# A change to a kernel

A Trainium2 kernel in raw Bass. Each change is traced through the code before it is run; then its result is given, and at the end why.

## The inputs

From the reference program:

~~~python
kernel_name = 'mk_adaln_ffn_d2_seqx_r4_4a1fcb'
~~~

The reference program's inputs, by name, type and shape:

~~~text
x: float32 [16, 256, 256]
itok_B_0_2: int32 [16]
itok_B_0_30: int32 [16]
L0_cond_W1: float32 [256, 64]
L0_cond_b1: float32 [64]
L0_cond_v: float32 [64]
L0_ffn_wg: float32 [32, 256]
L0_ffn_w1: float32 [32, 256, 256]
L0_ffn_w2: float32 [32, 256, 256]
L0_ffn_w3: float32 [32, 256, 256]
L0_ffn_sw1: float32 [256, 256]
L0_ffn_sw2: float32 [256, 256]
L0_ffn_sw3: float32 [256, 256]
L1_cond_W: float32 [32, 256, 256]
L1_cond_b: float32 [32, 256]
L1_ffn_ln1_g: float32 [256]
L1_ffn_ln1_b: float32 [256]
L1_ffn_Wqkv: float32 [256, 768]
L1_ffn_Wproj: float32 [256, 256]
L1_ffn_ln2_g: float32 [256]
L1_ffn_ln2_b: float32 [256]
L1_ffn_Wgate: float32 [256, 8]
L1_ffn_W1: float32 [8, 256, 1024]
L1_ffn_b1: float32 [8, 1024]
L1_ffn_W2: float32 [8, 1024, 256]
L1_ffn_b2: float32 [8, 256]
~~~

## The kernel

This version passes the check below. Parts that the changes do not touch are left out, as marked.

~~~python
from contextlib import ExitStack
import numpy as np
import concourse.bass as bass
from concourse import mybir
F32 = mybir.dt.float32
BF16 = mybir.dt.bfloat16
F32R = mybir.dt.float32r
I32 = mybir.dt.int32
U32 = mybir.dt.uint32
ALU = mybir.AluOpType
ACT = mybir.ActivationFunctionType
AX = mybir.AxisListType
P = 128
B, T, D = 16, 256, 256
N = B * T
NT = N // P
TB = T // P
DC = D // P
A0 = 64
E0, K0, G0, KG0 = 32, 4, 8, 4
CAP0 = int(1.25 * N * K0 / E0)
S0 = E0 * CAP0
# ... lines 23 to 26 left out
H, HD = 16, 16
HP = 32
HG = P // HP
NG = H // HG
EPS = 1e-5
NEG = -1e30
class Mark:
    def __init__(self, sem, value):
        self.sem, self.value = sem, value
class Queue:
    def __init__(self, new_sem, name):
        self.new_sem, self.name = new_sem, name
        self.steps, self.seen, self.last = [], {}, None
    def stage(self, what):
        self.sem, self.count = self.new_sem(f"{self.name}_{what}"), 0
    def wait(self, *marks):
        for m in marks:
            if m is not None and self.seen.get(id(m.sem), 0) < m.value:
                self.seen[id(m.sem)] = m.value
                self.steps.append(lambda e, m=m: e.wait_ge(m.sem, m.value))
    def run(self, fn, *marks):
        self.wait(*marks)
        self.steps.append(fn)
    def mark(self, fn, *marks):
        self.wait(*marks)
        self.count += 1
        self.last = Mark(self.sem, self.count)
        self.steps.append(lambda e, s=self.sem: fn(e).then_inc(s, 1))
        return self.last
    def chain(self, fn, *marks):
        return self.mark(fn, self.last, *marks)
    def play(self, engine):
        for step in self.steps:
            step(engine)
class Lane:
    def __init__(self, sem):
        self.sem, self.count = sem, 0
    def dma(self, queue, fn, *marks):
        queue.wait(*marks)
        self.count += 16
        queue.steps.append(lambda e: fn(e).then_inc(self.sem, 16))
        return Mark(self.sem, self.count)
def wide(ap, axis, shape):
    return ap.unsqueeze(axis).broadcast_to(shape)
def shape_constants():
    p = np.arange(P)
    ident = np.eye(P, dtype=np.float32)
    before = (p[:, None] < p[None, :]).astype(np.float32)
# ... lines 75 to 87 left out
    small = np.concatenate([
        np.tile(np.arange(G0), (P, 1)), np.tile(np.arange(E0), (P, 1)),
        np.tile(np.arange(E0) * CAP0 - S0, (P, 1)), np.tile(np.arange(E1) * CAP1 - S1, (P, 1)),
# ... lines 91 to 98 left out
def bass_adaln_ffn(nc, io, out, debug=None):
    ctx = ExitStack()
    with ctx:
        return _build(nc, ctx, io, out, debug)
def _build(nc, ctx, io, out, debug):
    def sem(name):
        return ctx.enter_context(nc.semaphore(name))
    def lanes(name, n):
        return [Lane(sem(f"{name}{i}")) for i in range(n)]
    def sb(name, shape, dt=F32, scope=ctx):
        return scope.enter_context(nc.sbuf_tensor(name, shape, dt))
    pe, act, dve, pool, sp = (Queue(sem, n) for n in ("pe", "act", "dve", "pool", "sp"))
    engines = [pe, act, dve, pool]
    def stage(name):
        for q in engines:
            q.stage(name)
    def meet(*queues):
        ends = [q.last for q in queues]
        for q in queues:
            q.wait(*ends)
    stage("pool0")
    PS = ctx.enter_context(nc.psum_tensor("banks", [P, 8, 512], F32))
    pooled = nc.dram_tensor("pooled", (N, D), F32, kind="Internal").ap()
    table0 = nc.dram_tensor("table0", (S0, 1), U32, kind="Internal").ap()
    done0 = nc.dram_tensor("done0", (S0 + 1, D), F32, kind="Internal").ap()
    normed = nc.dram_tensor("normed", (N + 1, D), F32, kind="Internal").ap()
    table1 = nc.dram_tensor("table1", (S1, 2), F32, kind="Internal").ap()
    X = sb("X", [P, NT, D])
    BIG = sb("BIG", [P, DC * N])
    XFT = BIG[:, :].rearrange("p (c n) -> p c n", c=DC)
    ident = sb("ident", [P, P])
    before = sb("before", [P, P])
# ... lines 131 to 136 left out
    heads = small[:, G0 + 2 * E0 + E1 + DC:]
    w_pick0 = sb("w_pick0", [P, NT, K0])
    slot0 = sb("slot0", [P, NT, K0], U32)
    pair1 = sb("pair1", [P, NT, K1, 2])
    w_pick1 = pair1[:, :, :, 1]
# ... lines 142 to 154 left out
    def load_x(q, w):
        x_ready[q] = x_in[q].dma(sp, lambda e: e.dma_start(
            X[:, q * 8:q * 8 + w, :], x_v[:, q * 8:q * 8 + w, :]))
# ... lines 158 to 186 left out
    NXF = 4
    xf_out = lanes("xf_out", NXF)
    XF = sb("XF", [P, NXF, TB, D], scope=s)
# ... lines 190 to 224 left out
    M = {}
    def transposes(bank, src, waits):
        for c in range(DC):
            for t in range(TB):
                fn = lambda e, c=c, t=t: e.transpose(PS[:, bank, c * T + t * P:c * T + (t + 1) * P],
                                                     src(t)[:, c * P:(c + 1) * P], ident[:, :])
                if c == DC - 1 and t == TB - 1:
                    return pe.mark(fn, *waits)
                pe.run(fn, *waits)
    def bank2(bank, n=T):
        return PS[:, bank, :].rearrange("p (a n) -> p a n", n=n)
    def p_transpose(b):
        m = transposes(0, lambda t: X[:, TB * b + t, :], [c_base, x_ready[b // 4], M.get(("xT", b - 1))])
        M["xT", b] = act.mark(lambda e: e.activation(xT[:, b % 2, :, :], bank2(0), ACT.Copy), m, M.get(("hid", b - 2)))
    def p_hidden(b):
        for c in range(DC):
            fn = lambda e, c=c: e.matmul(PS[0:A0, 1, 0:T], w1c[:, c, :], xT[:, b % 2, c, :], start=(c == 0), stop=(c == DC - 1))
            if c < DC - 1:
                pe.run(fn, M["xT", b], M.get(("aT", b - 1)), c_cond)
        M["hid", b] = m = pe.mark(fn)
        M["aT", b] = act.mark(lambda e: e.activation(aT[:, b % 2, :], PS[0:A0, 1, 0:T], ACT.Tanh, bias=b1c[:, 0:1]),
                              m, c_cond, M.get(("sc", b - 2)))
    def p_mask(b):
        i = b % 2
        dve.mark(lambda e: e.scalar_tensor_tensor(mask[:, i, :, :], poolc[:, 1, :, :], kind[:, 0, b:b + 1],
                                                  poolc[:, 0, :, :], ALU.mult, ALU.add), M.get(("msc", b - 2)))
        M["mask", b] = dve.chain(lambda e: e.scalar_tensor_tensor(mask[:, i, :, :], poolc[:, 2, :, :], kind[:, 1, b:b + 1],
                                                                  mask[:, i, :, :], ALU.mult, ALU.add))
    def p_scores(b):
        i = b % 2
        M["sc", b] = m = pe.mark(lambda e: e.matmul(PS[:, 2, 0:T], vb[:, :], aT[:, i, :], start=True, stop=True),
                                 M["aT", b], m_vb, M.get(("msc", b - 1)))
        M["msc", b] = dve.mark(lambda e: e.tensor_tensor(msc[:, i, :, :], mask[:, i, :, :], wide(PS[:, 2, 0:T], 1, [P, TB, T]),
                                                         ALU.add), m, M["mask", b], M.get(("exp", b - 2)))
        m = dve.chain(lambda e: e.tensor_reduce(nmax[:, i, :], msc[:, i, :, :], AX.X, ALU.max, negate=True))
        for c in range(TB):
            m2 = act.mark(lambda e, c=c: e.activation(pr[:, i, c, :], msc[:, i, c, :], ACT.Exp, bias=nmax[:, i, c:c + 1],
                                                      accum_out=psum_[:, i, c:c + 1]), m, M.get(("prT_pe", b - 2)),
                          M.get(("pinv", b - 2)))
        M["exp", b] = m2
# ... lines 265 to 293 left out
    def p_turn_back(b):
        m = transposes(5, lambda t: XF[:, b % NXF, t, :], [M["XF", b], M.get(("XFT", b - 1))])
        M["XFT_pe", b] = m
        M["XFT", b] = act.mark(lambda e: e.activation(XFT[:, :, b * T:(b + 1) * T], bank2(5), ACT.Copy), m)
    R = 4
    class Router:
# ... lines 300 to 315 left out
        def choose(self, g, logits, m_logits):
# ... lines 317 to 324 left out
            if self.groups:
                G = self.groups
# ... lines 327 to 339 left out
                SG = [P, R, G, E // G]
# ... lines 341 to 364 left out
        def rank(self, g, bank):
# ... lines 366 to 381 left out
            M["slot" + self.tag, g] = dve.chain(lambda e: e.tensor_scalar(
                self.slots[:, t0:t0 + R, :], self.sf[:, :, :], float(self.cap * E), None, ALU.add))
    router0 = Router(region, "0", E0, K0, G0, CAP0, base0, w_pick0, slot0)
    GB = R // TB
    scat0 = Lane(sem("scat0"))
# ... lines 387 to 399 left out
    def p_dispatch(b):
        if b % GB != GB - 1:
            return
        g = b // GB
        router0.rank(g, 7)
        for bb in range(b - GB + 1, b + 1):
            for t in range(TB):
                for k in range(K0):
                    M["scat0"] = scat0.dma(pool, lambda e, bb=bb, t=t, k=k: e.indirect_dma_start(
                        table0, bass.IndirectOffsetOnAxis(ap=slot0[:, TB * bb + t, k:k + 1], axis=0),
                        token[:, TB * bb + t:TB * bb + t + 1].bitcast(U32), None, bounds_check=S0 - 1, oob_is_err=False),
                        M["slot0", g], filled0, c_base)
# ... lines 412 to 429 left out
    NXE = 3
    CH = 512
    NCH = N // CH
# ... lines 433 to 442 left out
    def split(hi, lo, x, hi_marks, lo_marks=()):
        m_hi = act.mark(lambda e: e.activation(hi, x, ACT.Copy), *hi_marks)
        m_lo = dve.mark(lambda e: e.tensor_tensor(lo, x, hi.bitcast(F32), ALU.subtract), m_hi, *lo_marks)
        return m_hi, m_lo
    def product(o, a, b, start, stop, marked, *waits):
        for k, (i, j) in enumerate(((0, 0), (0, 1), (1, 0))):
            fn = lambda e, k=k, i=i, j=j: e.matmul(o, a[i], b[j], start=start and k == 0, stop=stop and k == 2,
                                                   skip_group_check=True)
            if marked and k == 2:
                return pe.mark(fn)
            pe.run(fn, *waits)
    parts = [(0, k) for k in range(NCH)] + [(n + 1, 0) for n in range(E0)]
    NPT = len(parts)
    W0, U, Dn = {}, {}, {}
    def load_w0(j):
        names = ("L0_ffn_sw1", "L0_ffn_sw3", "L0_ffn_sw2") if j == 0 else ("L0_ffn_w1", "L0_ffn_w3", "L0_ffn_w2")
        for i, name in enumerate(names):
            src = io[name] if j == 0 else io[name][j - 1]
            W0[j] = w_in[j % NW0].dma(sp, lambda e, i=i, src=src: e.dma_start(
                w0[:, j % NW0, i, :].rearrange("p (c f) -> p c f", c=DC), src.rearrange("(c p) f -> p c f", p=P)),
                *[M.get(("w_split", j - NW0, q)) for q in range(3)])
    def split_w(j, i):
        if j > E0:
            return
        flat = lambda t: t[:, j % 2, i, :, :].rearrange("p c f -> p (c f)")
        free = Dn.get(j - 2) if i == 2 else U.get(j - 2)
        _, M["w_split", j, i] = split(flat(hi_w), flat(lo_w), w0[:, j % NW0, i, :], [W0[j], free])
# ... lines 470 to 473 left out
    XE, O = {}, {}
    def load_xe(n):
        for i in range(NS0):
            XE[n] = xe_in[n % NXE].dma(pool, lambda e, i=i: e.indirect_dma_start(
                xe[:, n % NXE, i, :], None, pooled, bass.IndirectOffsetOnAxis(ap=idx0[:, n, i:i + 1], axis=0)),
                m_idx0, *all_stored, M.get(("turned", n - NXE)))
    TURN, OUT = 4, 6
    t_free, o_free, free_h, hidden_free = [None] * 2, [None] * 2, [None] * 2, [None] * 2
    def tokens_x(k):
        i = k % 2
        for c in range(DC):
            _, M["x", k, c] = split(
                hi_x[:, i, c * CH:(c + 1) * CH], lo_x[:, i, c * CH:(c + 1) * CH], XFT[:, c, k * CH:(k + 1) * CH],
                [M.get(("up", k - 2))])
# ... lines 488 to 506 left out
    def up_unit(pt, hc, q, w):
# ... lines 508 to 522 left out
        def finish():
            dst = (slice(None), pt % 2, hc, slice(q * w, (q + 1) * w))
            _, M["h", pt, hc, q] = split(hi_h[dst], lo_h[dst], hidden[:, i, 0:w],
                                                            [m2, M.get(("down", pt - 2))])
            hidden_free[i] = M["h", pt, hc, q]
        flush()
        waiting.append(finish)
        M["up", pt] = U[j] = m
    def flush():
        while waiting:
            waiting.pop(0)()
    def down_pair(pt, u):
        j = parts[pt][0]
        n_tiles = (CH if j == 0 else CAP0) // P
        tiles = range(2 * u, min(2 * u + 2, n_tiles))
        if not tiles:
            return
        bank = OUT + u % 2
        ready = [M.get(("h", pt, hc, q)) for hc in range(2) for q in range(2)]
        for i in tiles:
            for hc in range(2):
                m = product(PS[:, bank, (i % 2) * D:(i % 2 + 1) * D], [t[:, pt % 2, hc, i * P:(i + 1) * P] for t in (hi_h, lo_h)],
                            [t[:, j % 2, 2, hc, :] for t in (hi_w, lo_w)], hc == 0, hc == 1, i == tiles[-1] and hc == 1,
                            *ready, M["w_split", j, 2], o_free[u % 2])
        w = len(tiles)
        if j == 0:
            tt = parts[pt][1] * n_tiles + 2 * u
            o_free[u % 2] = dve.mark(lambda e: e.tensor_tensor(X[:, tt:tt + 2, :], X[:, tt:tt + 2, :], bank2(bank), ALU.add), m)
        else:
            n = j - 1
            o_free[u % 2] = M["res", n, u] = dve.mark(lambda e: e.tensor_copy(
                res[:, n % 2, 2 * u:2 * u + w, :], PS[:, bank, 0:w * D].rearrange("p (a n) -> p a n", n=D)), m, O.get(n - 2))
        M["down", pt] = Dn[j] = m
    def store_res(n):
        O[n] = res_out[n % 2].dma(sp, lambda e: e.dma_start(
            done0[n * CAP0:(n + 1) * CAP0, :].rearrange("(p s) d -> p s d", p=P), res[:, n % 2, :, :]),
            *[M["res", n, u] for u in range(3)])
    for i in range(3):
        split_w(0, i)
    load_w0(NW0)
    tokens_x(0)
    for n in range(2):
        load_xe(n)
    for pt in range(NPT + 1):
        if pt < NPT:
            j, k = parts[pt]
            if j:
                for h in range(4):
                    up_unit(pt, h // 2, h % 2, CAP0 // 2)
                    if h < 2:
                        split_w(j + 1, h)
                if j + 1 < E0:
                    load_xe(j + 1)
            else:
                for h in range(2):
                    up_unit(pt, h, 0, CH)
                    if k == NCH - 1:
                        split_w(1, h)
        flush_now = pt >= NPT - 1
        if flush_now:
            flush()
        nxt = pt + 1
        turning = nxt < NPT and parts[nxt][0] > 0
        if turning:
            turn_xe(parts[nxt][0] - 1, range(2))
        elif nxt < NPT:
            tokens_x(nxt)
        if pt > 0:
            down_pair(pt - 1, 0)
        if turning:
            turn_xe(parts[nxt][0] - 1, range(2, 3))
        if pt > 0:
            down_pair(pt - 1, 1)
            down_pair(pt - 1, 2)
            if parts[pt - 1][0]:
                store_res(parts[pt - 1][0] - 1)
        if pt < NPT and (j or k == NCH - 1):
            split_w(j + 1, 2)
            if j + 1 + NW0 <= E0:
                load_w0(j + 1 + NW0)
    all_done0 = [O[E0 - 2], O[E0 - 1]]
    layer0.close()
    stage("attn")
    meet(pe, act, dve, pool)
    region = ExitStack()
    ctx.enter_context(region)
    s = region
    ends = (pe.last, act.last, dve.last, pool.last)
    for q in (sp, pool, act, dve):
        q.wait(*ends, *all_done0)
    NGA = 2
    G0b = sb("G0b", [P, NGA, TB, K0, D], scope=s)
    WS = sb("WS", [P, 2, DC, D], scope=s)
    BS = sb("BS", [P, 2, D], scope=s)
    wqkv = sb("wqkv", [P, DC, 3 * D], scope=s)
    wproj = sb("wproj", [P, DC, D], scope=s)
    wgate = sb("wgate", [P, DC, E1], scope=s)
    lng = sb("lng", [P, 4, DC], scope=s)
    ropec = sb("ropec", [P, TB, 2, 2, HD // 2], scope=s)
    causal_f = sb("causal_f", [P, P], scope=s)
    causal = sb("causal", [P, HG, P], BF16, scope=s)
    ident_b = sb("ident_b", [P, P], BF16, scope=s)
    x1T = sb("x1T", [P, DC, T], scope=s)
    XC = sb("XC", [P, 3, TB, D], scope=s)
    st = sb("st", [P, 2, TB, 6], scope=s)
    mv = sb("mv", [P, 2, TB, 2], scope=s)
    ve = sb("ve", [P, 2, TB], scope=s)
    rs = sb("rs", [P, 2, TB], scope=s)
    xn = sb("xn", [P, TB, D], scope=s)
    hT1 = sb("hT1", [P, DC, T], scope=s)
    NP_ = 4
    QK = sb("QK", [P, TB, 2, H, NP_, HD], F32R, s)
    VP = sb("VP", [P, 2, TB, H, HP], scope=s)
    rm = sb("rm", [P, 2, 2, 2, H, HD], scope=s)
    HQ = P // (NP_ * HD)
    qT = sb("qT", [P, NG, HG // HQ, T], F32R, s)
    kT = sb("kT", [P, NG, HG // HQ, T], F32R, s)
    NPN = 2
    smax = sb("smax", [P, NPN, 2 * HG], scope=s)
    PN = sb("PN", [P, NPN, 3, 512], scope=s)
    PT = sb("PT", [P, NPN, 3, 512], scope=s)
    oT = sb("oT", [P, 2, NG, T], scope=s)
    rsum = sb("rsum", [P, TB, H], scope=s)
    at = sb("at", [P, TB, H, HD], scope=s)
    atT = sb("atT", [P, DC, T], scope=s)
    XR = sb("XR", [P, 2, TB, D], scope=s)
    NXN = 2
    XN2 = sb("XN2", [P, NXN, TB, D], scope=s)
    h2T = atT
    lgs = sb("lgs", [P, R * E1], scope=s)
    router1 = Router(region, "1", E1, K1, 0, CAP1, base1, w_pick1, slot1)
    gat0 = lanes("gat0_", NGA)
    ws_in = lanes("ws_in", 2)
    scat1 = Lane(sem("scat1"))
    xn_out = lanes("xn_out", NXN)
    base_out = Lane(sem("base_out"))
    attn_in = Lane(sem("attn_in"))
    out_v = out.rearrange("b (c p) d -> p (b c) d", p=P)
    for dst, src in ((causal_f[:, :], io["c_causal"]),
                     (wqkv[:, :, :], io["L1_ffn_WqkvT"].rearrange("(c p) f -> p c f", p=P)),
                     (wproj[:, :, :], io["L1_ffn_Wproj"].rearrange("(c p) f -> p c f", p=P)),
                     (wgate[:, :, :], io["L1_ffn_Wgate"].rearrange("(c p) f -> p c f", p=P)),
                     (lng[:, :, :], io["ln_cols"]), (ropec[:, :, :, :, :], io["c_rope"])):
        c_attn = attn_in.dma(sp, lambda e, d=dst, s_=src: e.dma_start(d, s_))
    W_all = io["L1_cond_W"].rearrange("c i o -> (c i) o")
    w1e_in = lanes("w1e_in", 2)
    W1E = {}
    def load_w1e(n, *marks):
        v = BIG[:, (n % 2) * N:(n % 2 + 1) * N]
        w1e_in[n % 2].dma(sp, lambda e: e.dma_start(v[:, 0:DC * F1].rearrange("p (c f) -> p c f", c=DC),
                                                    io["L1_ffn_W1"][n].rearrange("(c p) f -> p c f", p=P)), *marks)
        W1E[n] = w1e_in[n % 2].dma(sp, lambda e: e.dma_start(v[:, DC * F1:].rearrange("p (c f) -> p c f", f=D),
                                                             io["L1_ffn_W2"][n].rearrange("(c p) f -> p c f", p=P)))
    load_w1e(0)
    load_w1e(1)
    errands = []
    def run_errands(n):
        for _ in range(min(n, len(errands))):
            errands.pop(0)()
    def gather(b):
        def result(t, k):
            M["g0", b] = gat0[b % NGA].dma(pool, lambda e: e.indirect_dma_start(
                G0b[:, b % NGA, t, k, :], None, done0,
                bass.IndirectOffsetOnAxis(ap=slot0[:, TB * b + t, k:k + 1], axis=0)), M.get(("comb", b - NGA)), fill_end)
        def matrix(c):
            ws_in[b % 2].dma(pool, lambda e: e.indirect_dma_start(
                WS[:, b % 2, c, :], None, W_all, bass.IndirectOffsetOnAxis(ap=cat_row[:, b, c:c + 1], axis=0)),
                M.get(("xc_pe", b - 2)))
        def bias():
            M["ws", b] = ws_in[b % 2].dma(pool, lambda e: e.indirect_dma_start(
                BS[:, b % 2, :], None, io["L1_cond_b"], bass.IndirectOffsetOnAxis(ap=cat_id[:, b:b + 1], axis=0)),
                M.get(("xc", b - 2)))
        for t in range(TB):
            for k in range(K0):
                errands.append(lambda t=t, k=k: result(t, k))
        for c in range(DC):
            errands.append(lambda c=c: matrix(c))
        errands.append(bias)
    gather(0)
    run_errands(8)
    m_vp0 = pool.mark(lambda e: e.memset(VP[:, :, :, :, :], 0.0))
    m_vp0 = pool.mark(lambda e: e.memset(VP[:, :, :, :, HD:HD + 1], 1.0), m_vp0)
    run_errands(99)
    gather(1)
    run_errands(99)
    for j in range(HG):
        dve.mark(lambda e, j=j: e.tensor_copy(causal[:, j, :], causal_f[:, :]), c_attn)
    m_causal = dve.mark(lambda e: e.tensor_copy(ident_b[:, :], ident[:, :]))
    TBANK, OBANK, LBANK = 3, 5, 6
    light_free = [None, None]
    lcount = [0]
    def light():
        i = lcount[0] % 2
        lcount[0] += 1
        return i, LBANK + i, light_free[i]
    def combine(b, half=None):
        for t in range(TB) if half is None else (half,):
            tt = TB * b + t
            for k in range(K0):
                M["comb", b] = dve.chain(lambda e, t=t, k=k, tt=tt: e.scalar_tensor_tensor(
                    X[:, tt, :], G0b[:, b % NGA, t, k, :], w_pick0[:, tt, k:k + 1], X[:, tt, :], ALU.mult, ALU.add),
                    M["g0", b])
    def a_turn(b):
        i, bank, free = light()
        m = transposes(bank, lambda t: X[:, TB * b + t, :], [M["comb", b], free])
        light_free[i] = M["x1T", b] = act.mark(lambda e: e.activation(x1T[:, :, :], bank2(bank), ACT.Copy),
                                               m, M.get(("xc_pe", b - 1)))
    def tokens_by(bank, src, w, waits):
        for t in range(TB):
            for c in range(DC):
                fn = lambda e, t=t, c=c: e.matmul(PS[:, bank, t * D:(t + 1) * D], src[:, c, t * P:(t + 1) * P], w(c),
                                                  start=(c == 0), stop=(c == DC - 1))
                if t == TB - 1 and c == DC - 1:
                    return pe.mark(fn)
                pe.run(fn, *waits)
    pending = [[], []]
    def run_pending():
        pending.append([])
        for f in pending.pop(0):
            f()
    def norm(src, j, dst, dst_free, then):
        for t in range(TB):
            dve.mark(lambda e, t=t: e.bn_stats(st[:, j, t, :], src[:, t, :]), dve.last)
        for t in range(TB):
            dve.chain(lambda e, t=t: e.bn_aggr(mv[:, j, t, :], st[:, j, t, :]))
        m = dve.chain(lambda e: e.tensor_scalar(ve[:, j, :], mv[:, j, :, 1], EPS, None, ALU.add))
        m = pool.mark(lambda e: e.tensor_tensor(rs[:, j, :], ve[:, j, :], nhalf[:, :], ALU.pow), m, m_nhalf)
        def scale():
            for t in range(TB):
                m2 = dve.mark(lambda e, t=t: e.tensor_scalar(dst[:, t, :], src[:, t, :], mv[:, j, t, 0:1], rs[:, j, t:t + 1],
                                                             ALU.subtract, ALU.mult), m, *dst_free)
            then(m2)
        pending[-1].append(scale)
    def a_matrix(b):
        i, bank, free = light()
        M["xc_pe", b] = m = tokens_by(bank, x1T, lambda c: WS[:, b % 2, c, :], [M["x1T", b], M["ws", b], free])
        light_free[i] = M["xc", b] = dve.mark(lambda e: e.tensor_tensor(
            XC[:, b % 3, :, :], bank2(bank), wide(BS[:, b % 2, :], 1, [P, TB, D]), ALU.add), m, M.get(("xr", b - 3)))
        norm(XC[:, b % 3, :, :], 0, xn, [M.get(("xn_pe", b - 1))], lambda m: M.update({("xn", b): m}))
    def affine_turn(src, waits, j, dst, dst_free):
        i, bank, free = light()
        m = transposes(bank, src, [*waits, free])
        for c in range(DC):
            light_free[i] = act.mark(lambda e, c=c: e.activation(
                dst[:, c, :], PS[:, bank, c * T:(c + 1) * T], ACT.Identity,
                bias=lng[:, j + 1, c:c + 1], scale=lng[:, j, c:c + 1]), m, dst_free, c_attn)
        return m, light_free[i]
    def a_norm_turn(b):
        M["xn_pe", b], M["hT1", b] = affine_turn(lambda t: xn[:, t, :], [M["xn", b]], 0, hT1, M.get(("v_pe", b - 1)))
    def a_qk(b, t):
        i, bank, free = light()
        for c in range(DC):
            fn = lambda e, c=c: e.matmul(PS[:, bank, :], hT1[:, c, t * P:(t + 1) * P], wqkv[:, c, 0:2 * D],
                                         start=(c == 0), stop=(c == DC - 1))
            if c < DC - 1:
                pe.run(fn, M["hT1", b], free, c_attn)
        m = pe.mark(fn)
        halves = "p q (h a f) -> p q (h a) f"
        src = PS[:, bank, :].rearrange("p (q h f) -> p q h f", q=2, f=HD // 2)
        for cs in range(2):
            m1 = dve.mark(lambda e, cs=cs: e.tensor_tensor(
                rm[:, t, cs, :, :, :].rearrange("p q h (a f) -> p q (h a) f", a=2), src,
                wide(ropec[:, t, cs, :, :], 2, [P, 2, 2 * H, HD // 2]), ALU.mult), m, M.get(("qk_split", b - 1, t)), c_attn)
        light_free[i] = m1
        h8 = HD // 2
        dst = rm[:, t, 0, :, :, :]
        pool.mark(lambda e: e.tensor_tensor(dst[:, :, :, 0:h8], rm[:, t, 0, :, :, 0:h8], rm[:, t, 1, :, :, h8:], ALU.subtract),
                  m1)
        M["qk", b, t] = pool.mark(lambda e: e.tensor_tensor(
            dst[:, :, :, h8:], rm[:, t, 1, :, :, 0:h8], rm[:, t, 0, :, :, h8:], ALU.add))
    def a_split_qk(b, t):
        for q in range(2):
            x = wide(rm[:, t, 0, q, :, :], 2, [P, H, 2, HD])
            hi, lo = ((QK[:, t, q, :, 0::2, :], QK[:, t, q, :, 1::2, :]) if q == 0 else
                      (QK[:, t, q, :, 0:2, :], QK[:, t, q, :, 2:4, :]))
            _, M["qk_split", b, t] = split(hi, lo, x, [M["qk", b, t], M.get(("qk_pe", b - 1))])
    def a_v(b):
        i, bank, free = light()
        M["v_pe", b] = m = tokens_by(bank, hT1, lambda c: wqkv[:, c, 2 * D:3 * D], [M["hT1", b], free])
        light_free[i] = M["vp", b] = act.mark(lambda e: e.activation(
            VP[:, b % 2, :, :, 0:HD], PS[:, bank, :].rearrange("p (t h f) -> p t h f", t=TB, h=H), ACT.Copy), m,
            m_vp0, M.get(("pv", b - 2)))
    def a_turn_heads(b, q, g):
        i, bank, free = light()
        for x in range(HG // HQ):
            for t in range(TB):
                h0 = g * HG + x * HQ
                fn = lambda e, x=x, t=t, h0=h0: e.transpose(
                    PS[:, bank, x * T + t * P:x * T + (t + 1) * P],
                    QK[:, t, q, h0:h0 + HQ, :, :].rearrange("p h s f -> p (h s f)").bitcast(F32), ident[:, :])
                if not (x == HG // HQ - 1 and t == TB - 1):
                    pe.run(fn, M["qk_split", b, 0], M["qk_split", b, 1], free)
        M["qk_pe", b] = m = pe.mark(fn)
        if q == 0:
            light_free[i] = M["qT", b, g] = act.mark(lambda e: e.activation(
                qT[:, g, :, :], bank2(bank), ACT.Copy), m, M.get(("scores", b - 1, g)))
        else:
            light_free[i] = M["kT", b, g] = dve.mark(lambda e: e.tensor_copy(
                kT[:, g, :, :], bank2(bank)), m, M.get(("scores", b - 1, g)))
    s_free = [None] * 3
    def open_masked(b, g, part, o, mask):
        pe.run(lambda e: e.matmul(o, ident_b[:, :], mask, start=True, stop=False, skip_group_check=True),
               s_free[part], m_causal, M["qT", b, g], M["kT", b, g])
    def scores(b, g):
        slot = g % NPN
        rows_ = P // HQ
        head = lambda t_, j, c0, c1: t_[(j % HQ) * rows_:(j % HQ + 1) * rows_, g, j // HQ, c0:c1]
        marks = [None] * 3
        for r in range(HQ):
            open_masked(b, g, r, PS[:, r, :].rearrange("p (x h k) -> p x h k", x=2, h=2)[:, :, 1, :], causal[:, 0:2, :])
            for x in range(2):
                fn = lambda e, x=x, r=r: e.matmul(PS[:, r, x * T:(x + 1) * T], head(qT, r + 2 * x, P, T), head(kT, r + 2 * x, 0, T),
                                                  start=False, stop=True, skip_group_check=True)
                if x == 0:
                    pe.run(fn)
            marks[r] = pe.mark(fn)
            if r == 0:
                open_masked(b, g, 2, PS[:, 2, :].rearrange("p (x k) -> p x k", x=HG), causal[:, :, :])
            pe.wait(marks[2])
            for j in (r, r + 2):
                fn = lambda e, j=j: e.matmul(PS[:, 2, j * P:(j + 1) * P], head(qT, j, 0, P), head(kT, j, 0, P),
                                             start=False, stop=True, skip_group_check=True)
                if j == r:
                    pe.run(fn)
            marks[2] = pe.mark(fn)
        for part in range(3):
            heads_, col = (2, 2 * part) if part < 2 else (HG, HG)
            M["smax", b, g, part] = dve.mark(lambda e, part=part, col=col, heads_=heads_: e.tensor_reduce(
                smax[:, slot, col:col + heads_], PS[:, part, :].rearrange("p (x k) -> p x k", x=heads_), AX.X, ALU.max, negate=True),
                marks[part], M.get(("exp", slot)))
        M["scores", b, g] = pe.last
    def exponentials(b, g, part):
        slot = g % NPN
        heads_, width, col = (2, T, 2 * part) if part < 2 else (HG, P, HG)
        for x in range(heads_):
            s_free[part] = act.mark(lambda e, x=x: e.activation(
                PN[:, slot, part, x * width:(x + 1) * width], PS[:, part, x * width:(x + 1) * width], ACT.Exp,
                bias=smax[:, slot, col + x:col + x + 1]), M["smax", b, g, part], M.get(("turned_p", slot)))
        M["exp", slot] = M["exp", b, g] = s_free[part]
    t_free1 = [None, None]
    tcount = [0]
    def turn_p(b, g, part):
        slot = g % NPN
        i = tcount[0] % 2
        tcount[0] += 1
        bank = TBANK + i
        if part < 2:
            srcs = []
            for x in range(2):
                j = part + 2 * x
                srcs += [PN[:, slot, 2, j * P:(j + 1) * P], PN[:, slot, part, x * T:x * T + P]]
        else:
            srcs = [PN[:, slot, j % 2, (j // 2) * T + P:(j // 2 + 1) * T] for j in range(HG)]
        for k, src in enumerate(srcs):
            fn = lambda e, k=k, src=src: e.transpose(PS[:, bank, k * P:(k + 1) * P], src, ident[:, :])
            if k < HG - 1:
                pe.run(fn, M["exp", b, g], t_free1[i])
        m = pe.mark(fn)
        if part < 2:
            t_free1[i] = act.mark(lambda e: e.activation(PT[:, slot, part, :], PS[:, bank, :], ACT.Copy), m, M.get(("pv", slot)))
        else:
            t_free1[i] = dve.mark(lambda e: e.tensor_copy(PT[:, slot, part, :], PS[:, bank, :]), m, M.get(("pv", slot)))
        M["PT", b, g, part] = t_free1[i]
        M["turned_p", slot] = m
    o_free1 = [None]
    def values(b, g):
        slot = g % NPN
        for j in range(HG):
            hh = g * HG + j
            rows_ = slice(HP * j, HP * (j + 1))
            pe.run(lambda e, hh=hh, j=j, rows_=rows_: e.matmul(
                PS[rows_, OBANK, 0:T], VP[:, b % 2, 0, hh, :], PT[:, slot, j % 2, (j // 2) * T:(j // 2 + 1) * T],
                start=True, stop=False, skip_group_check=True), *[M["PT", b, g, q] for q in range(3)], o_free1[0], M["vp", b])
            fn = lambda e, hh=hh, j=j, rows_=rows_: e.matmul(
                PS[rows_, OBANK, P:T], VP[:, b % 2, 1, hh, :], PT[:, slot, 2, j * P:(j + 1) * P],
                start=False, stop=True, skip_group_check=True)
            if j < HG - 1:
                pe.run(fn)
        M["pv", b] = M["pv", slot] = m = pe.mark(fn)
        o_free1[0] = M["oT", b] = act.mark(lambda e: e.activation(oT[:, b % 2, g, :], PS[:, OBANK, 0:T], ACT.Copy), m, M.get(("o_pe", b - 2)))
    def a_outputs(b, t):
        i, bank, free = light()
        for g in range(NG):
            fn = lambda e, g=g: e.transpose(PS[:, bank, g * P:(g + 1) * P], oT[:, b % 2, g, t * P:(t + 1) * P], ident[:, :])
            if g < NG - 1:
                pe.run(fn, M["oT", b], free)
        M["o_pe", b] = m = pe.mark(fn)
        v = PS[:, bank, :].rearrange("p (h f) -> p h f", h=H)
        dve.mark(lambda e: e.reciprocal(rsum[:, t, :], v[:, :, HD]), m)
        light_free[i] = M["at", b] = dve.chain(lambda e: e.tensor_tensor(
            at[:, t, :, :], v[:, :, 0:HD], wide(rsum[:, t, :], 2, [P, H, HD]), ALU.mult), M.get(("at_pe", b - 1)))
    def a_out_turn(b):
        i, bank, free = light()
        M["at_pe", b] = m = transposes(bank, lambda t: at[:, t, :, :].rearrange("p h f -> p (h f)"), [M["at", b], free])
        light_free[i] = M["atT", b] = act.mark(lambda e: e.activation(atT[:, :, :], bank2(bank), ACT.Copy), m, M.get(("proj", b - 1)), M.get(("lg1", b - 1)))
    def a_proj(b):
        i, bank, free = light()
        M["proj", b] = m = tokens_by(bank, atT, lambda c: wproj[:, c, :], [M["atT", b], free])
        j = b % 2
        light_free[i] = M["xr", b] = dve.mark(lambda e: e.tensor_tensor(XR[:, j, :, :], bank2(bank), XC[:, b % 3, :, :], ALU.add),
                                              m, M.get(("base", b - 2)))
        def store(m2):
            M["xn2", b] = m2
            M["xn_out", b] = xn_out[b % NXN].dma(sp, lambda e: e.dma_start(
                normed[b * T:(b + 1) * T, :].rearrange("(c p) d -> p c d", p=P), XN2[:, b % NXN, :, :]), m2)
        norm(XR[:, j, :, :], 1, XN2[:, b % NXN, :, :], [M.get(("xn_out", b - NXN)), M.get(("xn2_pe", b - NXN))], store)
        M["base", b] = pool.mark(lambda e: e.tensor_tensor(X[:, TB * b:TB * b + TB, :], X[:, TB * b:TB * b + TB, :], XR[:, j, :, :], ALU.add),
                                 M["xr", b])
        M["base_out"] = base_out.dma(sp, lambda e: e.dma_start(out_v[:, TB * b:TB * b + TB, :], X[:, TB * b:TB * b + TB, :]), M["base", b])
    def a_gate_turn(b):
        M["xn2_pe", b], M["h2T", b] = affine_turn(lambda t: XN2[:, b % NXN, t, :], [M["xn2", b]], 2, h2T, M.get(("lg1", b - 1)))
    def a_gate(b):
        i, bank, free = light()
        for t in range(TB):
            for c in range(DC):
                fn = lambda e, t=t, c=c: e.matmul(PS[:, bank, t * E1:(t + 1) * E1], h2T[:, c, t * P:(t + 1) * P], wgate[:, c, :],
                                                  start=(c == 0), stop=(c == DC - 1))
                if not (t == TB - 1 and c == DC - 1):
                    pe.run(fn, M["h2T", b], free)
        M["lg1", b] = pe.mark(fn)
        half = (b % GB) * TB * E1
        light_free[i] = dve.mark(lambda e: e.tensor_copy(lgs[:, half:half + TB * E1], PS[:, bank, 0:TB * E1]), M["lg1", b], dve.last)
    def a_choose(b):
        if b % GB == GB - 1:
            router1.choose(b // GB, lgs[:, :].rearrange("p (r e) -> p r e", r=R), dve.last)
    def a_dispatch(b):
        if b % GB != GB - 1:
            return
        g = b // GB
        i, bank, free = light()
        pe.wait(free)
        router1.rank(g, bank)
        light_free[i] = M["slot1", g]
        def entry(tt, k):
            M["scat1"] = scat1.dma(pool, lambda e: e.indirect_dma_start(
                table1, bass.IndirectOffsetOnAxis(ap=slot1[:, tt, k:k + 1], axis=0),
                pair1[:, tt, k, :], None, bounds_check=S1 - 1, oob_is_err=False), M["slot1", g], M["w1", g], m_pair, filled1)
        for tt in range(g * R, (g + 1) * R):
            for k in range(K1):
                errands.append(lambda tt=tt, k=k: entry(tt, k))
    def light_stages(b, g, gap):
        run_pending()
        for f, off in PLAN[g, gap]:
            if 0 <= b + off < B and not (b < 0 and f is gather):
                f(b + off)
        run_errands(2)
    turn = lambda q, g: lambda b: a_turn_heads(b, q, g)
    turn = lambda q, g: lambda b: a_turn_heads(b, q, g)
    PLAN = {
        (0, 0): [(a_turn, 1), (turn(0, 1), 0)],
        (0, 1): [(a_gate_turn, -2)],
        (0, 2): [(a_matrix, 1), (turn(1, 1), 0)],
        (0, 3): [(a_gate, -2)],
        (1, 0): [(turn(0, 2), 0), (lambda b: combine(b, 0) if b > 1 else None, 2)],
        (1, 1): [(a_norm_turn, 1)],
        (1, 2): [(turn(1, 2), 0), (a_choose, -2)],
        (1, 3): [(lambda b: a_qk(b, 0), 1)],
        (2, 0): [(lambda b: a_outputs(b, 0), -1), (lambda b: a_outputs(b, 1), -1), (lambda b: combine(b, 1) if b > 1 else None, 2)],
        (2, 1): [(turn(0, 3), 0), (lambda b: a_qk(b, 1), 1)],
        (2, 2): [(turn(1, 3), 0), (a_out_turn, -1)],
        (2, 3): [(a_dispatch, -2), (a_v, 1)],
        (3, 0): [(lambda b: a_split_qk(b, 0), 1), (lambda b: a_split_qk(b, 1), 1), (a_proj, -1)],
        (3, 1): [],
        (3, 2): [(turn(0, 0), 1), (gather, 3)],
        (3, 3): [(turn(1, 0), 1)],
    }
    combine(0)
    combine(1)
    gather(2)
    for g in range(NG):
        for gap in range(4):
            light_stages(-1, g, gap)
    for b in range(B + 2):
        for g in range(NG):
            b1, g1 = (b, g - 1) if g >= 1 else (b - 1, g - 1 + NG)
            b2, g2 = (b, g - 2) if g >= 2 else (b - 1, g - 2 + NG)
            if b < B:
                scores(b, g)
            light_stages(b, g, 0)
            if b < B:
                exponentials(b, g, 0)
            if 0 <= b1 < B:
                turn_p(b1, g1, 0)
                turn_p(b1, g1, 1)
            if b < B:
                exponentials(b, g, 1)
            light_stages(b, g, 1)
            if 0 <= b1 < B:
                turn_p(b1, g1, 2)
            if b < B:
                exponentials(b, g, 2)
            light_stages(b, g, 2)
            if 0 <= b2 < B:
                values(b2, g2)
            light_stages(b, g, 3)
    run_errands(99)
    region.close()
    stage("experts1")
    meet(pe, act, dve, pool)
    region = ExitStack()
    ctx.enter_context(region)
    s = region
    ends = (pe.last, act.last, dve.last, pool.last)
    all_normed = [M["xn_out", b] for b in range(B - NXN, B)]
    for q in (sp, pool, act, dve):
        q.wait(*ends, *all_normed, M["base_out"])
    HS = 512
    NH = CAP1 // HS
    NS1 = HS // P
    FC = F1 // P
    tab = sb("tab", [P, E1, CAP1 // P, 2], scope=s)
    xe1 = X[:, 0:3 * NS1, :].rearrange("p (u i) d -> p u i d", u=3)
    res1 = X[:, 3 * NS1:6 * NS1, :].rearrange("p (u i) d -> p u i d", u=3)
    hi_w1, lo_w1 = (sb(n, [P, 2, 2 * DC * F1], F32R, s) for n in ("hi_w1", "lo_w1"))
    hi_x1, lo_x1 = (sb(n, [P, 2, DC, HS], F32R, s) for n in ("hi_x1", "lo_x1"))
    hi_h1, lo_h1 = (sb(n, [P, FC, HS], F32R, s) for n in ("hi_h1", "lo_h1"))
    x1 = sb("x1", [P, 2, HS], scope=s)
    NHF = 3
    hidden1 = sb("hidden1", [P, NHF, HS], scope=s)
    b1s = sb("b1s", [P, E1, FC], scope=s)
    b2s = sb("b2s", [P, 2, D], scope=s)
    lng1 = sb("lng1", [P, 4, DC], scope=s)
    xe1_in = lanes("xe1_in", 3)
    b2_in = lanes("b2_in", 2)
    res1_out = lanes("res1_out", 3)
    tab_in = Lane(sem("tab_in")).dma(sp, lambda e: e.dma_start(
        tab[:, :, :, :], table1.rearrange("(e p i) w -> p e i w", e=E1, p=P)), M["scat1"])
    e1_in = Lane(sem("e1_in"))
    e1_in.dma(sp, lambda e: e.dma_start(b1s[:, :, :], io["b1_cols"]))
    c_e1 = e1_in.dma(sp, lambda e: e.dma_start(lng1[:, :, :], io["ln_cols"]))
    units = [(n, h) for n in range(E1) for h in range(NH)]
    X1, B2, O1 = {}, {}, {}
    def who(n, h, i):
        return tab[:, n, h * NS1 + i, 0:1].bitcast(U32)
    def load1(u):
        n, h = units[u]
        for i in range(NS1):
            X1[u] = xe1_in[u % 3].dma(pool, lambda e, i=i: e.indirect_dma_start(
                xe1[:, u % 3, i, :], None, normed, bass.IndirectOffsetOnAxis(ap=who(n, h, i), axis=0)),
                tab_in, M.get(("t1", u - 3)), fill_end)
        if h == 0:
            B2[n] = b2_in[n % 2].dma(sp, lambda e: e.dma_start(b2s[:, n % 2, :], io["L1_ffn_b2"][n].partition_broadcast(P)),
                                     M.get(("r1", u - NH - 1)))
    NWQ = 8
    WQ = 2 * DC * F1 // NWQ
    def split_w1(n, k):
        if n >= E1:
            return
        cols = slice(k * WQ, (k + 1) * WQ)
        free = M.get(("u1", NH * (n - 1) - 1)) if k < NWQ // 2 else M.get(("d1", NH * (n - 1) - 1))
        _, M["w1_split", n] = split(hi_w1[:, n % 2, cols], lo_w1[:, n % 2, cols],
                                    BIG[:, (n % 2) * N + k * WQ:(n % 2) * N + (k + 1) * WQ], [W1E[n], free])
    tb_free, x1_free = [None, None], [None, None]
    def turn1(u):
        for c in range(DC):
            for i in range(NS1):
                fn = lambda e, c=c, i=i: e.transpose(PS[:, c, i * P:(i + 1) * P], xe1[:, u % 3, i, c * P:(c + 1) * P], ident[:, :])
                if i < NS1 - 1:
                    pe.run(fn, X1[u], tb_free[c])
            m = pe.mark(fn)
            tb_free[c] = dve.mark(lambda e, c=c: e.tensor_scalar(
                x1[:, c, :], PS[:, c, :], lng1[:, 2, c:c + 1], lng1[:, 3, c:c + 1], ALU.mult, ALU.add),
                m, c_e1, x1_free[c])
            _, M["x1eT", u, c] = split(hi_x1[:, u % 2, c, :], lo_x1[:, u % 2, c, :], x1[:, c, :],
                                       [tb_free[c], M.get(("u1", u - 2))])
            x1_free[c] = M["x1eT", u, c]
        M["t1", u] = m
    ub_free, hf_free = [None] * 3, [None] * NHF
    ub = [0]
    waiting1 = []
    def up1(u):
        n, h = units[u]
        for f in range(FC):
            k, hs = ub[0] % 3, ub[0] % NHF
            ub[0] += 1
            for c in range(DC):
                col = c * F1 + f * P
                m = product(PS[:, 2 + k, :], [t[:, n % 2, col:col + P] for t in (hi_w1, lo_w1)],
                            [t[:, u % 2, c, :] for t in (hi_x1, lo_x1)], c == 0, c == DC - 1, c == DC - 1,
                            M["w1_split", n], M["x1eT", u, 0], M["x1eT", u, 1], ub_free[k])
            ub_free[k] = mh = act.mark(lambda e, f=f, k=k, hs=hs: e.activation(
                hidden1[:, hs, :], PS[:, 2 + k, :], ACT.Gelu, bias=b1s[:, n, f:f + 1]), m, c_e1, hf_free[hs])
            def finish(f=f, hs=hs, mh=mh):
                _, M["h1", u, f] = split(hi_h1[:, f, :], lo_h1[:, f, :], hidden1[:, hs, :], [mh, M.get(("d1", u - 1))])
                hf_free[hs] = M["h1", u, f]
            if waiting1:
                waiting1.pop()()
            waiting1.append(finish)
            if f % 2:
                split_w1(n + 1, h * NWQ // 2 + f // 2)
        waiting1.pop()()
        M["u1", u] = m
    db_free = [None, None]
    def down1(u):
        n, h = units[u]
        for f in range(FC):
            for i in range(NS1):
                col = DC * F1 + f * D
                last = f == FC - 1 and i % 2 == 1
                m = product(PS[:, 5 + i // 2, (i % 2) * D:(i % 2 + 1) * D], [t[:, f, i * P:(i + 1) * P] for t in (hi_h1, lo_h1)],
                            [t[:, n % 2, col:col + D] for t in (hi_w1, lo_w1)], f == 0 and i % 2 == 0, last, last,
                            M["h1", u, f], db_free[i // 2])
                if last:
                    done(u, i // 2, m)
        M["d1", u] = m
    def done(u, q, m):
        n, h = units[u]
        db_free[q] = M["r1", u] = dve.mark(lambda e: e.tensor_tensor(
            res1[:, u % 3, 2 * q:2 * q + 2, :], bank2(5 + q), wide(b2s[:, n % 2, :], 1, [P, 2, D]), ALU.add),
            m, B2[n], O1.get(u - 3))
        for i in range(2 * q, 2 * q + 2):
            mg = dve.mark(lambda e, i=i: e.tensor_scalar(res1[:, u % 3, i, :], res1[:, u % 3, i, :],
                                                         tab[:, n, h * NS1 + i, 1:2], None, ALU.mult), M["r1", u])
            O1[u] = res1_out[u % 3].dma(pool, lambda e, i=i: e.indirect_dma_start(
                out_rows, bass.IndirectOffsetOnAxis(ap=who(n, h, i), axis=0), res1[:, u % 3, i, :], None,
                bounds_check=N - 1, oob_is_err=False, compute_op=ALU.add),
                mg, M["base_out"], *[O1.get(v) for v in range(u - 2 - h, u - h)])
    out_rows = out.rearrange("b t d -> (b t) d")
    load1(0)
    load1(1)
    for k in range(NWQ):
        split_w1(0, k)
    turn1(0)
    for u in range(len(units)):
        n, h = units[u]
        up1(u)
        if u + 1 < len(units):
            turn1(u + 1)
        if u + 2 < len(units):
            load1(u + 2)
        down1(u)
        if h == NH - 1 and n + 2 < E1:
            load_w1e(n + 2, M["w1_split", n])
    sp.wait(*[O1[u] for u in range(len(units) - 3, len(units))], M["base_out"], fill_end, filled0, filled1,
            *all_done0, *all_stored, *all_normed, M["scat0"], M["scat1"])
# ... lines 1158 to 1160 left out
    def _(e):
        sp.play(e)
    @block.gpsimd
    def _(e):
        pool.play(e)
    @block.tensor
    def _(e):
        pe.play(e)
    @block.scalar
    def _(e):
        act.play(e)
    @block.vector
    def _(e):
        dve.play(e)
# ... lines 1175 to 1188 left out
def kernel(**inputs):
    import concourse.bacc as _bacc
    from concourse.bass_utils import run_bass_kernel_spmd as _run
    nc = _bacc.Bacc("TRN2", target_bir_lowering=False, num_devices=1)
    arrays = lay_out(inputs)
    io = {k: nc.dram_tensor(f"in_{k}", v.shape, mybir.dt.from_np(v.dtype), kind="ExternalInput").ap() for k, v in arrays.items()}
    out = nc.dram_tensor("out_0", (B, T, D), F32, kind="ExternalOutput").ap()
    bass_adaln_ffn(nc, io, out)
    r = _run(nc, [{f"in_{k}": v for k, v in arrays.items()}], core_ids=[0])
    return r.results[0]["out_0"]
~~~

## The check

Each version is built for the chip and then run in the instruction-level simulator with its race detector on. The run must end, and the outputs must be finite and agree with the reference within bounds. A version can fail by a data race, a semaphore race, a deadlock, NaN or inf, wrong values, a read of memory that it has not written, or a refusal by the build. The simulator fills memory that was never written with NaN and refuses most reads of bytes that still belong to an earlier tile.

## Change 1, to the kernel above

~~~diff
--- before.py
+++ after.py
@@ -692,12 +692,8 @@
             M["ws", b] = ws_in[b % 2].dma(pool, lambda e: e.indirect_dma_start(
                 BS[:, b % 2, :], None, io["L1_cond_b"], bass.IndirectOffsetOnAxis(ap=cat_id[:, b:b + 1], axis=0)),
                 M.get(("xc", b - 2)))
-        for t in range(TB):
-            for k in range(K0):
-                errands.append(lambda t=t, k=k: result(t, k))
-        for c in range(DC):
-            errands.append(lambda c=c: matrix(c))
-        errands.append(bias)
+        errands[0:0] = [lambda t=t, k=k: result(t, k) for t in range(TB) for k in range(K0)] + [
+            lambda c=c: matrix(c) for c in range(DC)] + [bias]
     gather(0)
     run_errands(8)
     m_vp0 = pool.mark(lambda e: e.memset(VP[:, :, :, :, :], 0.0))
@@ -970,21 +966,21 @@
     turn = lambda q, g: lambda b: a_turn_heads(b, q, g)
     PLAN = {
         (0, 0): [(a_turn, 1), (turn(0, 1), 0)],
-        (0, 1): [(a_gate_turn, -2)],
-        (0, 2): [(a_matrix, 1), (turn(1, 1), 0)],
+        (0, 1): [(turn(1, 1), 0), (a_gate_turn, -2)],
+        (0, 2): [(a_matrix, 1)],
         (0, 3): [(a_gate, -2)],
         (1, 0): [(turn(0, 2), 0), (lambda b: combine(b, 0) if b > 1 else None, 2)],
-        (1, 1): [(a_norm_turn, 1)],
-        (1, 2): [(turn(1, 2), 0), (a_choose, -2)],
+        (1, 1): [(turn(1, 2), 0)],
+        (1, 2): [(a_norm_turn, 1), (a_choose, -2)],
         (1, 3): [(lambda b: a_qk(b, 0), 1)],
         (2, 0): [(lambda b: a_outputs(b, 0), -1), (lambda b: a_outputs(b, 1), -1), (lambda b: combine(b, 1) if b > 1 else None, 2)],
-        (2, 1): [(turn(0, 3), 0), (lambda b: a_qk(b, 1), 1)],
-        (2, 2): [(turn(1, 3), 0), (a_out_turn, -1)],
-        (2, 3): [(a_dispatch, -2), (a_v, 1)],
-        (3, 0): [(lambda b: a_split_qk(b, 0), 1), (lambda b: a_split_qk(b, 1), 1), (a_proj, -1)],
-        (3, 1): [],
-        (3, 2): [(turn(0, 0), 1), (gather, 3)],
-        (3, 3): [(turn(1, 0), 1)],
+        (2, 1): [(turn(0, 3), 0), (turn(1, 3), 0)],
+        (2, 2): [(lambda b: a_qk(b, 1), 1), (a_out_turn, -1)],
+        (2, 3): [(a_v, 1)],
+        (3, 0): [(a_proj, -1), (lambda b: a_split_qk(b, 0), 1), (lambda b: a_split_qk(b, 1), 1)],
+        (3, 1): [(a_dispatch, -2), (turn(0, 0), 1)],
+        (3, 2): [(turn(1, 0), 1), (gather, 3)],
+        (3, 3): [],
     }
     combine(0)
     combine(1)
~~~

### Trace

1. Hunks.
 - `gather`: its 11 closures (8 `result`, 2 `matrix`, 1 `bias`) go to the front of `errands` by `errands[0:0] = [...]`, not the back. Touched: `G0b`, `WS`, `BS`, lanes `gat0_`, `ws_in`, and when `scat1` entries are issued.
 - `PLAN`, groups 0 to 2: `turn(1,1)` moves to (0,1), ahead of `a_gate_turn`; `turn(1,2)` to (1,1); `a_norm_turn` to (1,2); `turn(1,3)` to (2,1); `a_qk(b,1)` to (2,2). Touched: `QK`, `kT`, `hT1`, `rm`, banks 6 and 7.
 - `PLAN`, group 3: `a_dispatch` goes from (2,3) to (3,1); `a_proj` is placed before the splits in (3,0); `turn(0,0)` goes to (3,1), `turn(1,0)` to (3,2); (3,3) becomes empty.

2. Closures first. Each lambda binds `t`, `k` or `c` by default argument and `errands` is mutated in place, so `run_errands` sees the same list. `gather(0)`, `run_errands(8)` issues the 8 results; the memsets follow; `run_errands(99)` takes the two matrices and the bias. `gather(1)` drains likewise. Their order inside one gather is the old one.

3. Does `gather(2)` capture missing marks? It is queued before warm-up. Gaps (0,0) to (0,3) at b=-1 issue results 0..7, whose free mark `("comb", 0)` exists from `combine(0)`. Gap (1,0) issues both matrices, reading `("xc_pe", 0)`, set by `a_matrix(0)` in (0,2). Gap (1,1) issues the bias with `("xc", 0)`. The reads and rewrites of `WS[:,0]` and `BS[:,0]` are therefore ordered.

4. Middle trip, b=5: `gather(8)` is called in (3,2). Results go out in (3,2), (3,3) and b=6 (0,0), (0,1); matrices in (0,2), bias in (0,3). Their free marks are comb 6 (finished at b=4, (2,0)), and xc_pe 6 and xc 6 (b=5, (0,2)). `combine(8, 0)` runs at b=6 (1,0) and takes `M["g0", 8]` after all eight increments, 128 in total on `gat0[0]` for that trip. The Trainium skill (DMA page) warns that several transfers sharing one semaphore prove nothing before the full count; this wait is the full count, and the next user of the lane waits for comb 8. Last call: b=12 gives `gather(15)`; b=13 is filtered by `b + off < B`.

5. Can front insertion starve or reverse two gathers? One iteration offers 32 errand slots and a gather takes 11, so none is left when the next arrives. Dispatch entries number 4·K1 every two iterations. K1's value is on a line left out; leftovers stay in the list, and each entry addresses its own `tt` of `slot1` and `pair1`, so lateness overwrites nothing of its source. The last dispatch, b=17 (3,1) for token block 15, is followed by three gaps and `run_errands(99)`, before `M["scat1"]` is read for `tab_in`. Being last in that list, those entries leave the final scat1 count in `M`.

6. `QK` has one buffer. `a_split_qk(b+1, t)` in (3,0) waits for `M.get(("qk_pe", b))`, a key that every `a_turn_heads(b, ...)` replaces. Would a moved turn fall after that capture? For b=5 the turns are: group 0 at b=4 (3,1), (3,2); group 1 at b=5 (0,0), (0,1); group 2 at (1,0), (1,1); group 3 both at (2,1). The last precedes (3,0), so the captured mark is `turn(1,3)`. The low half on DVE waits for `m_hi`, which follows that wait on ACT. Turns of block 6 begin at (3,1), after both splits, and wait for both `qk_split` marks.

7. Are `qT` and `kT` present and free? `scores(5,1)` opens group 1 after (0,1); `scores(5,2)` after (1,1); `scores(5,3)` after (2,1); `scores(6,0)` after (3,2). All keys exist. Overwrite of slice g waits for `("scores", b-1, g)`; `turn(0,0)` for block 6 at b=5 (3,1) finds `scores(5,0)` already recorded. Warm-up issues `a_qk(0,0)` (1,3), `a_qk(0,1)` (2,2), splits (3,0), turns (3,1) and (3,2), so `scores(0,0)` has inputs.

8. The deferred norm. `run_pending` fires a `scale` two gaps later: `a_matrix(b+1)` in (0,2) gives `M["xn", b+1]` at the start of (1,0). `a_norm_turn` in (1,2) comes after it, and `a_qk(b+1,0)` in (1,3) after that. The next `a_matrix` captures `xn_pe` one iteration later. `hT1` is rewritten after `v_pe` of the previous block; `a_v` at (2,3) still follows `a_qk(.,1)` at (2,2) on PE, whose matmuls complete in program order, so that mark covers all `hT1` readers.

9. `rm[:,1]` is written at (2,2), waiting for `("qk_split", b-1, 1)` in its own numbering, recorded in the previous iteration's (3,0). The split reads after the pool mark `("qk", b, 1)`. The two pool writes touch disjoint halves and read none of each other's output.

10. `a_proj` before the splits: `atT` for block b-1 was made in (2,2). Its norm chain on DVE now stands unbroken ahead of the split writes, with `dve.last` and `chain` linking each step; its scale runs at the start of (3,2) after the pool's `rs` mark. `XN2` marks for block b-3 exist. The `atT`/`h2T` alias: `a_out_turn` waits for proj and lg1 of the preceding block, and `a_gate_turn` one iteration later has its PE transposes behind the projection. Neither user moved.

11. Banks 6 and 7 change their parity assignment. Each `light()` user passes `light_free[i]` to PE and replaces it with its last reader: kT's DVE copy, qT's ACT copy, `m1` after both rope products, the final affine ACT. Could `a_dispatch` take a bank still being read? `pe.wait(free)` precedes `rank`, and `M["slot1", g]` becomes its release. The body of `rank` is partly left out, yet the bank is a parameter. By the Trainium skill's PSUM page a collision needs the same bank and quadrant at once; the printed handoffs exclude it.

12. Router state: `a_gate` (0,3), `a_choose` (1,2), `a_dispatch` (3,1) keep their sequence, and the next gate copy into `lgs` is in the following iteration. `dve.last` at choose is any mark at or after that copy. Inner lines of `choose` are left out; nothing printed puts a new writer between choose and rank except users of their own buffers.

13. Deadlock: every wait names a mark already appended when the waiter is appended, so the construction order is one valid execution order of all queues. No `M[...]` lookup above misses its key, and no operand, dtype or allocation changed.

14. Weighing: no fault found. The riskiest new access is the ACT/DVE write of `QK` in (3,0) against the last head turn of the previous block, closed by `M.get(("qk_pe", b - 1))` with `turn(1,3)` now in (2,1). Residual doubt lies in the unseen `rank` and `choose` lines. The forecast is a pass.

Verdict before the run: it passes the check (chance of passing: 93 in 100).

### Result

The version passed the check.

## Why change 1 passed

A near version failed with a semaphore race:

~~~text
SemaphoreRace: DVE (I-19857) waits for semaphore $135 gat0_0 >= 480, which can be met by Pool (I-1701) (incremented it to 400), Pool (I-1704) (incremented it to 416), Pool (I-1709) (incremented it to 432), Pool (I-1712) (incremented it to 448), Pool (I-1715) (incremented it to 464), Pool (I-1718) (incremented it to 480) and also by Pool (I-1709) (incremented it to 432), Pool (I-1712) (incremented it to 448), Pool (I-1715) (incremented it to 464), Pool (I-1718) (incremented it to 480), Pool (I-1721) (incremented it to 496), Pool (I-1724) (incremented it to 512): on hardware the wait may pass after either.
~~~

From that version to this one:

~~~diff
--- before.py
+++ after.py
@@ -693,10 +693,6 @@
                 BS[:, b % 2, :], None, io["L1_cond_b"], bass.IndirectOffsetOnAxis(ap=cat_id[:, b:b + 1], axis=0)),
                 M.get(("xc", b - 2)))
-        for t in range(TB):
-            for k in range(K0):
-                errands.append(lambda t=t, k=k: result(t, k))
-        for c in range(DC):
-            errands.append(lambda c=c: matrix(c))
-        errands.append(bias)
+        errands[0:0] = [lambda t=t, k=k: result(t, k) for t in range(TB) for k in range(K0)] + [
+            lambda c=c: matrix(c) for c in range(DC)] + [bias]
     gather(0)
     run_errands(8)
~~~

The easiest place to break was the `gat0` count read by `combine`, because `a_dispatch` now queues its scatters in (3,1), one gap before `gather` in (3,2). `combine(b, 0)` runs in the next iteration's (1,0) and waits for whatever `M["g0", b]` holds while the code is being built.

The near version appended the gather's closures behind those scatters. For `gather(6)`, called at b=3, seven gaps of `run_errands(2)` lie between the dispatch and `combine(6, 0)`, which is 14 slots. Its message shows a wait for 480 while the lane goes on to 496 and 512. This is the fourth gather on `gat0_0`, whose full count is 4·128 = 512, so only six of the eight results had been issued. The other eight slots fit 4·K1 = 8 scatters; K1 = 2 is inferred, since its line is left out.

Here `errands[0:0] = ...` puts the gather first. (3,2), (3,3), (0,0) and (0,1) issue all eight results, and the wait is for 512. The message shows that 480 can also be met with the increments to 496 and 512, which are the last two results of the same gather. The DMA page's rule agrees: transfers in flight on one semaphore can fill each other's counts, so only the full count shows that the data landed.

The trace in hindsight. The forecast was right. Step 4 decided it: it places the eight results in four gaps and has `combine(8, 0)` wait for the full count.

Step 5 is false in "followed by three gaps": only (3,2) and (3,3) follow (3,1). Three `run_errands(2)` calls remain, the first in (3,1) itself; the conclusion stands.

Step 14 is false in "The riskiest new access is the ACT/DVE write of `QK`": the near run failed on the `gat0_0` count instead. The trace never said that appended gathers would sit behind the scatters.

Steps 5, 11 and 12 touched left-out lines: K1, `rank` and `choose`. The pass settles these for the simulator only; the chip was not run.

To carry over. When work sharing a drip-fed queue of deferred DMAs is moved, count the slots between each DMA's queueing and the point where its consumer captures the mark, and check that the captured value is the full count of all its transfers, or that every increment it leaves out is ordered after the wait or after the increments it counts.
